# A change to a kernel

A Trainium2 kernel in raw Bass. Each change is traced through the code before it is run; then its result is given, and at the end why.

## The inputs

The reference program's inputs, by name, type and shape:

~~~text
x: float32 [8, 256, 1024]
condB_coeff: float32 [8]
itok_B_2_6: int32 [8]
mask_Bx4096x4096_ik1: int32 [8, 1024, 1024]
L0_cond_W: float32 [1024, 1024]
L0_cond_b: float32 [1024]
L1_cond_W_gate: float32 [2752, 1024]
L1_cond_W_up: float32 [2752, 1024]
L1_cond_W_down: float32 [1024, 2752]
L1_cond_A_gate: float32 [1, 16, 16, 1024]
L1_cond_B_gate: float32 [1, 16, 2752, 16]
L1_cond_A_up: float32 [1, 16, 16, 1024]
L1_cond_B_up: float32 [1, 16, 2752, 16]
L1_cond_A_down: float32 [1, 16, 16, 2752]
L1_cond_B_down: float32 [1, 16, 1024, 16]
~~~

## The kernel

This version passes the check below. Parts that the changes do not touch are left out, as marked.

~~~python
from contextlib import ExitStack
import numpy as np
import concourse.bass as bass
from concourse import mybir
P = 128
B, S, H, F, ADAPTERS, RANK = 8, 256, 1024, 2752, 16, 16
LORA_SCALE = 0.5
BLOCKS, HALVES = 2, 2
N = HALVES * S
HT = H // P
KQ = HT // 2
FT = -(-F // P)
HALF = F % P
# ... lines 14 to 19 stand in the diff
TR = 3 * R2
DR = 2 * RANK
S_RING, M_RING, S_BANKS = 4, 6, 6
G_RING, D_RING = 4, 8
D_RAW = 14
OT_RING, FX_RING, LW_RING, X1_RING, XIN_RING = 3, 6, 2, 3, 2
PRODUCTS = ["p1", "p5", "p6", "p3", "p7", "p2", "p4"]
FIRST_PRODUCTS = ["p1", "p2", "p5", "p6", "p3", "p7", "p4"]
ADDED = ["p5", "p6", "p3", "p7", "p2", "p4"]
FUSED = ["q1", "q2", "q3", "q4"]
# ... lines 30 to 32 left out
MOVING = {"p1": "b11", "p5": "t1", "p6": "t2", "p3": "b22", "p7": "t3", "p2": "b21", "p4": "t4",
# ... lines 34 to 40 left out
def pe_order():
    order = [("s", m) for m in range(2 * len(first_stage_order()))]
    for s in range(BLOCKS):
        order += [("g", s, 0, "p1"), ("g", s, 0, "p2")] + [("ta", s, k) for k in range(KQ)]
        order += [("g", s, 0, "p5")] + [("ta", s, k) for k in range(KQ, HT)]
        order += [("g", s, 0, u) for u in FIRST_PRODUCTS[3:]]
        for f in range(1, PAIRS):
            order += [("g", s, f, u) for u in PRODUCTS[:4]] + [("td", s, f - 1)]
            order += [("g", s, f, u) for u in PRODUCTS[4:]]
        order += [("g", s, PAIRS, u) for u in FUSED[:2]] + [("td", s, PAIRS - 1)]
# ... lines 51 to 62 stand in the diff
        order = pe_order()
        self.done = {key: i + 1 for i, key in enumerate(order)}
        self.items = [key for key in order if key[0] in ("g", "d", "l")]
        self.index = {key: n for n, key in enumerate(self.items)}
        self.first_tiles = first_stage_order()
        self.place_items()
# ... lines 69 to 77 left out
        for key in self.items:
# ... lines 79 to 83 left out
    def group(self, key):
        return key[:3] if key[0] in ("g", "l") else key[:4]
    def place_entries(self):
# ... lines 87 to 90 left out
        for key in self.items:
# ... lines 92 to 97 left out
            elif g[0] == "g" and g[2] == PAIRS:
                at = {u: (*g, u) for u in FUSED}
                names = {"a11": ("a", at["q1"]), "a12": ("a", at["q2"]), "sum": ("m", at["q3"]), "neg": ("m", at["q4"])}
            else:
                at = {u: (*g, u) for u in PRODUCTS}
# ... lines 103 to 122 left out
def build(nc, x, mask, coeff, w0, bias, wgu, wgu_half, wd, wd_left, a_gu, a_down, b_gu, b_down, idx, ident, own,
# ... lines 124 to 126 left out
    ds = bass.ds
    plan = Plan()
    at, done, slot_of, entry = plan.index, plan.done, plan.slot, plan.entry
# ... lines 130 to 136 left out
    with ExitStack() as ctx:
        def sb(stack, name, shape, dt):
            return stack.enter_context(nc.sbuf_tensor(name, shape, dt))
        def sem(name):
            return ctx.enter_context(nc.semaphore(name))
        def sems(name, n):
            return [sem(f"{name}{i}") for i in range(n)]
        act_t = sb(ctx, "act_t", [P, HALVES * N], f32r)
# ... lines 145 to 165 left out
        with ExitStack() as ring:
# ... lines 167 to 169 left out
            with ExitStack() as gate:
# ... lines 171 to 173 left out
                ot = sb(gate, "ot", [P, 2 * OT_RING, N], f32r)
# ... lines 175 to 184 left out
                t_up = [sb(gate, f"t_up{h}", [TR, N], f32r) for h in range(HALVES)]
                t_neg = sb(gate, "t_neg", [TR, N], f32r)
                b_w = sb(gate, "b_w", [TR, 2 * HALVES, P], f32r)
                ad_in = sb(gate, "ad_in", [P, 4, FT * RANK], f32)
                lw = sb(gate, "lw", [P, LW_RING * HALVES, P], f32r)
                b_in0 = sb(gate, "b_in0", [TR, 2 * HALVES, 2 * P], f32)
                with ExitStack() as early:
                    a_in = sb(early, "a_in", [P, 8, H // P * RANK], f32)
# ... lines 193 to 207 stand in the diff
        def slot_ap(t, key):
            if key[0] == "d":
                return t[:, slot_of[key], :]
            return wide(t, slot_of[key])
        def raw_ap(g, name):
            if g[0] == "g":
# ... lines 214 to 219 left out
        def opd_sem(seg, name, kp):
# ... lines 221 to 223 left out
        pe_done = sem("pe_done")
        coeff_in, ident_in, late_in, idx_in = sem("coeff_in"), sem("ident_in"), sem("late_in"), sem("idx_in")
        coeffs_ready = sem("coeffs_ready")
        x0_loaded, x_loaded = sems("x0_loaded", 2 * HT), sems("x_loaded", XIN_RING)
        xh_ready, xl_ready = sem("xh_ready"), sem("xl_ready")
        w_loaded, w_ident = sems("w_loaded", 2), sem("w_ident")
        m_loaded = sems("m_loaded", M_RING)
        sign_ready, m_ready, m_hi_ready, m_lo_ready = sem("sign_ready"), sem("m_ready"), sem("m_hi_ready"), sem("m_lo_ready")
        x1_made = sem("x1_made")
        x1_stored = sems("x1_stored", X1_RING)
        fx_loaded = sems("fx_loaded", FX_RING)
        form_t, form_h, form_l = sem("form_t"), sem("form_h"), sem("form_l")
        raw_loaded = sems("raw_loaded", D_RAW)
        s_made, hi_ready, lo_ready = sem("s_made"), sem("hi_ready"), sem("lo_ready")
        a_loaded, ad_loaded, b_loaded = sem("a_loaded"), sem("ad_loaded"), sems("b_loaded", 2)
        lw_h, lw_l = sem("lw_h"), sem("lw_l")
        bw_h, bw_l = sem("bw_h"), sem("bw_l")
        ta_low, ta_sum, ta_own, t_hi, t_top = (sem(n) for n in ("ta_low", "ta_sum", "ta_own", "t_hi", "t_top"))
        t_ready, t_neg_ready = sem("t_ready"), sem("t_neg_ready")
        copied, c_made, silu_made, a_made = sem("copied"), sem("c_made"), sem("silu_made"), sem("a_made")
        tm, ot_h, ot_l = sem("tm"), sem("ot_h"), sem("ot_l")
        ot_stored = sems("ot_stored", OT_RING)
# ... lines 246 to 252 stand in the diff
            return s * (PAIRS * per + fused) + per * f
        def c_count(s, f, name):
            if f == PAIRS:
                return pair_base(s, f, 2, 2) + {"c11": 1, "c12": 2}[name]
            return pair_base(s, f, 2, 2) + {"c12": 1, "c22": 2}[name]
        def copy_count(s, f, name):
            return pair_base(s, f, 3, 1) + {"p1": 1, "p5": 2, "p6": 3}[name]
        def silu_count(s, f, half):
            return pair_base(s, f, 2, 2) + (1 + half if f == PAIRS else 2 - half)
# ... lines 262 to 269 stand in the diff
            names = [(s, kp, n) for kp in range(KP) for n in KP_ENTRIES] + [(s, KP, "b12"), (s, KP, "b11")]
            for i, e in enumerate(names):
                slot = (i + 1) % OT_RING
                ot_index[e], ot_slot[e], ot_before[e] = len(ot_index), slot, slot_user.get(slot)
                slot_user[slot] = e
                ot_turn[e] = stored[slot]
                stored[slot] += e[1] < KP and e[2] != "b12"
        def tm_count(s, kp, name):
            return (s * KP + kp) * 4 + {"t1": 1, "t3": 2, "t2": 3, "t4": 4}[name]
# ... lines 279 to 286 stand in the diff
            return [sum(ot_slot[e] == i for e in ot_index if e[0] <= s and e[1] < KP and e[2] != "b12")
                    for i in range(OT_RING)]
        TD_TILE = {"b11": 0, "b12": 0, "b21": 1, "b22": 1}
        FORM = ([("b11", k) for k in range(KQ)] + [("b21", k) for k in range(KQ)] + [("t1", k) for k in range(KQ)]
                + [(n, k) for k in range(KQ) for n in ("b22", "t3", "t2", "t4")])
        form_index = {e: i for i, e in enumerate(FORM)}
# ... lines 293 to 308 left out
        def lw_use(key):
            _, s, i = key
# ... lines 311 to 324 left out
        def _(sp):
# ... lines 326 to 343 left out
            def weight_dma(g, name):
                if plan.entry_after[g, name]:
                    sp.wait_ge(lo_ready, plan.entry_after[g, name])
                quad = {"a11": 0, "a21": 1, "a22": 2, "a12": 3}.get(name)
                if g[0] == "l":
                    src = wd_left[g[2], :, :]
                elif g[0] == "d":
                    src = wd[g[2], g[3], quad, :, :]
                elif g[2] == PAIRS:
                    src = wgu_half[int(name == "a12"), :, :]
                else:
                    src = wgu[g[2], quad, :, :]
                sp.dma_start(raw_ap(g, name), src).then_inc(raw_loaded[plan.load_turn[g, name][0]], 16)
# ... lines 357 to 393 left out
            sp.wait_ge(pe_done, done["s", first_half_end])
            for s in range(BLOCKS):
# ... lines 396 to 399 left out
                if s:
                    sp.wait_ge(out_stored[0], 32 * s)
                    sp.wait_ge(pe_done, last_down(s - 1))
                else:
                    sp.wait_ge(pe_done, last_s)
                for name, o, h in fx_loads[:-4 * KQ]:
                    fx_dma(s, name)
                for k, name in enumerate(("a11", "a21", "a22", "a12")):
                    for e, o, h in fx_loads[4 * (k - KQ):4 * (k + 1 - KQ) or None]:
                        fx_dma(s, e)
                    weight_dma(("g", s, 1), name)
                for f in range(2, FT):
                    for name in (("a11", "a12") if f == PAIRS else ("a11", "a21", "a22", "a12")):
                        weight_dma(("g", s, f), name)
                for seg in range(SEGS):
# ... lines 415 to 423 stand in the diff
                pool.wait_ge(ot_l, ot_index[e] + 1)
                s, kp, name = e
                slot = ot_slot[e]
                pool.dma_start(ops_d[s, kp, STORED[name], :, :], ot[:, 2 * slot:2 * slot + 2, :].rearrange("p a n -> p (a n)")
                               ).then_inc(ot_stored[slot], 16)
            def load_a_gu(adapter):
                for b in range(4):
                    src = a_gu[ds(adapter[b], 1), :, :].rearrange("a p (m n) -> (a p) m n", m=2)
                    dst = a_in[:, :, :].rearrange("p (h m b) n -> p h m b n", m=2, b=HALVES)[:, b // 2, :, b % 2, :]
                    pool.dma_start(dst, src).then_inc(a_loaded, 16)
            def load_b_gu(adapter, c):
                for q in range(3):
                    for b in range(4):
                        r = q * R2 + b % 2 * RANK
                        pool.dma_start(b_in[c % 2][r:r + RANK, b // 2 * 2:b // 2 * 2 + 2, :],
                                       b_gu[ds(adapter[b], 1), :, :, 2 * P * c:2 * P * (c + 1)].rearrange(
                                           "a r g n -> (a r) g n")).then_inc(b_loaded[c % 2], 16)
            def load_a_down(adapter):
# ... lines 442 to 453 stand in the diff
                    at_op = opd_at(seg, name, kp, 0)
                    pool.dma_start(op_d[:, at_op:at_op + 2, :].rearrange("p a n -> p (a n)"),
                                   ops_d[s, seg * SEGK + kp, STORED[name], :, :]
                                   ).then_inc(opd_loaded[opd_sem(seg, name, kp)], 16)
            def load_acc(s, h):
                pool.dma_start(acc[:, h, :].rearrange("p (b n) -> p b n", n=N),
                               x1_d[s, h, :, :, :].rearrange("b p n -> p b n")).then_inc(acc_loaded[h], 16)
# ... lines 461 to 468 left out
            adapter = adapters(0)
            pool.wait_ge(pe_done, last_s)
            for i in range(X1_RING):
                pool.wait_ge(x1_stored[i], 16 * x1_store_counts(BLOCKS - 1)[i])
# ... lines 473 to 475 left out
            for s in range(BLOCKS):
# ... lines 477 to 484 left out
                pool.wait_ge(ot_l, ot_index[s, KP - 1, "t4"] + 1)
                load_acc(s, 1)
                pool.wait_ge(pe_done, done["g", s, PAIRS - 1, "p4"])
# ... lines 488 to 490 left out
                    pool.wait_ge(ot_stored[i], 16 * stores_upto(s)[i])
                load_acc(s, 0)
                for u in PRODUCTS[2:6]:
                    load_operand(s, 0, u)
                pool.wait_ge(pe_done, done["g", s, PAIRS, "q4"])
                load_operand(s, 0, PRODUCTS[6])
# ... lines 497 to 519 stand in the diff
                return nc.scalar.activation(o, i, ACT.Copy)
            def sign(m):
                s, o, b = chunks[m]
                act.wait_ge(m_loaded[m % M_RING], 16 * (m // M_RING + 1))
                nc.scalar.activation(m_raw[:, m % M_RING, :], m_raw_i[:, m % M_RING, :], ACT.Identity,
                                     bias=ncoeff[:, 4 * s + b:4 * s + b + 1], scale=coeff2[:, 4 * s + b:4 * s + b + 1]
                                     ).then_inc(sign_ready, 1)
            def matrix_hi(m):
                act.wait_ge(m_ready, m + 1)
                if m >= S_RING:
                    act.wait_ge(pe_done, done["s", m - S_RING])
                copy(m_hi[:, m % S_RING, :], m_raw[:, m % M_RING, :]).then_inc(m_hi_ready, 1)
            def x_hi(j):
# ... lines 533 to 542 left out
                copy(xs[s][:, 2 * k, h * N:(h + 1) * N], src).then_inc(xh_ready, 1)
            def finish_x1(q):
                s, o, h = tiles1[q]
                act.wait_ge(pe_done, done["s", 2 * q + 1])
# ... lines 547 to 550 left out
            def form_hi(s, name, k):
# ... lines 552 to 556 left out
                copy(op_b[:, op_at(name, k, 0), :], fx_ap(s, (name, k))).then_inc(form_h, 1)
            def lora_a(key):
                _, s, i = key
                use = lw_use(key)
                if use >= LW_RING:
                    act.wait_ge(pe_done, done[lw_keys[use - LW_RING]])
                r = use % LW_RING * HALVES
                if key[0] == "ta":
                    act.wait_ge(a_loaded, 16 * 4 * (s + 1))
                    dst = lw[:, r:r + 2, 0:2 * R2].rearrange("p h (m r) -> p h m r", r=RANK)
                    src = a_in[:, :, i * RANK:(i + 1) * RANK].rearrange("p (h m) r -> p h m r", h=HALVES)
                    copy(dst, src).then_inc(lw_h, 1)
                else:
                    act.wait_ge(ad_loaded, 16 * 4 * (s + 1))
                    dst = lw[:, r:r + 2, :].rearrange("p h (b q r) -> p (h b) q r", q=4, r=RANK)
                    src = ad_in[:, :, i * RANK:(i + 1) * RANK]
                    copy(dst[:, :, 0, :], src)
                    copy(dst[:, :, 1, :], src).then_inc(lw_h, 1)
            def lora_b(s, f):
                c = f // 2
                act.wait_ge(b_loaded[c % 2], 16 * 12 * b_turn(s, c))
                if f:
                    act.wait_ge(pe_done, done["g", s, f - 1, "p4"])
                elif s:
                    act.wait_ge(pe_done, last_left(s - 1))
                copy(b_w[:, :, :], b_in[c % 2][:, :, f % 2 * P:(f % 2 + 1) * P]).then_inc(bw_h, 1)
            def prep(key):
                if plan.slot_free[key]:
# ... lines 585 to 593 stand in the diff
                    return
                g, name = plan.group(key), WEIGHT[key[-1]]
                if name in ("s2", "s3"):
                    src = raw_ap(g, {"s2": "a11", "s3": "a21"}[name])
                else:
                    src = raw_ap(g, name)
                if (g, name) in plan.made:
                    act.wait_ge(s_made, plan.made[g, name])
# ... lines 602 to 604 left out
                copy(slot_ap(hi, key), src).then_inc(hi_ready, 1)
            def operand_hi(e, src):
                if ot_before[e]:
                    s, kp, name = ot_before[e]
                    if kp == KP:
                        act.wait_ge(pe_done, last_left(s))
                    elif name in TD_TILE:
                        act.wait_ge(pe_done, done["td", s, 2 * kp + TD_TILE[name]])
                    if ot_turn[e]:
                        act.wait_ge(ot_stored[ot_slot[e]], 16 * ot_turn[e])
                copy(ot[:, 2 * ot_slot[e], :], src).then_inc(ot_h, 1)
            def form_t_gu(s):
                act.wait_ge(pe_done, done["ta", s, HT - 1])
                for n, half in enumerate((1, 0)):
                    low, t = ((u2, a32[:, 0, :]), (g1, g2))[n]
                    copy(low[0:2 * R2, :], ps[6 + half][2 * R2:4 * R2, :]).then_inc(ta_low, 1)
                    act.wait_ge(ta_own, 2 * (2 * s + n + 1))
                    for dst, r in ((t_gate[half], 0), (t_up[half], R2)):
                        copy(dst[R2:2 * R2, :], t[r:r + R2, :]).then_inc(t_hi, 1)
                act.wait_ge(t_ready, 4 * s + 2)
                nc.scalar.activation(t_neg[:, :], t_up[1][:, :], ACT.Copy, scale=-1.0).then_inc(t_neg_ready, 1)
            def store(s, hp, u):
                row, half = {"p3": (0, 1), "p7": (1, 1), "p2": (0, 0), "p4": (1, 0)}[u]
                h, cols = 2 * hp + row, slice(half * N, (half + 1) * N)
                act.wait_ge(d_added, d_count(s, SEGS - 1, hp, u))
                act.dma_start(out[s, h, :, cols], acc[:, h, cols]).then_inc(out_stored[h], 16)
            def seed_down(key):
                _, s, seg, hp, u = key
                n = seg * HP + hp
                g = s * SEGS * HP + n
                act.wait_ge(pe_done, done[key])
                if n == 0:
                    act.wait_ge(silu_made, silu_count(s, PAIRS - 1, 0))
                elif n == 1:
                    act.wait_ge(c_made, c_count(s, PAIRS, "c11"))
                else:
                    act.wait_ge(d_added, (g - 2) * len(ADDED) + ADDED.index("p2") + 1)
                copy(ps[3 * (g % 2) + 2][:, :], ps[3 * (g % 2)][:, :]).then_inc(d_seeded, 1)
            def form_t_down(s):
                act.wait_ge(pe_done, done["td", s, PAIRS])
                for half in range(HALVES):
                    n = HALVES * s + half
                    if n:
                        act.wait_ge(td_ready, 2 * n)
                    for b in range(2):
                        r, cols = 2 * DR * b, slice(b * S, (b + 1) * S)
                        nc.scalar.activation(td_w[r:r + DR, 0, cols], ps[6 + half][r + DR:r + 2 * DR, cols], ACT.Copy,
                                             scale=LORA_SCALE).then_inc(td_low, 1)
                    act.wait_ge(td_sum, 2 * (n + 1))
                    copy(td_h[:, :], td_w[0:DR, 1, :]).then_inc(td_hi, 1)
            def evict(key):
                _, s, f, u = key
# ... lines 657 to 791 left out
        def _(dve):
            def sub(o, a, b):
                return nc.vector.tensor_tensor(o, a, b, ALU.subtract)
            def add(o, a, b):
                return nc.vector.tensor_tensor(o, a, b, ALU.add)
            def mult(o, a, b):
                return nc.vector.tensor_tensor(o, a, b, ALU.mult)
            def form_matrix(m):
                s, o, b = chunks[m]
                w = s * HT + o
                if b == 0:
                    dve.wait_ge(w_loaded[w % 2], 16 * (w // 2 + 1))
                    tile = w_in[:, w % 2, o * P:(o + 1) * P]
                    add(tile, tile, ident_sb[:, :]).then_inc(w_ident, 1)
                    dve.wait_ge(w_ident, w + 1)
                dve.wait_ge(sign_ready, m + 1)
                add(m_raw[:, m % M_RING, :], m_raw[:, m % M_RING, :], w_in[:, w % 2, :]).then_inc(m_ready, 1)
            def matrix_lo(m):
                dve.wait_ge(m_hi_ready, m + 1)
                sub(m_lo[:, m % S_RING, :], m_raw[:, m % M_RING, :], m_hi[:, m % S_RING, :]).then_inc(m_lo_ready, 1)
            def x_lo(j):
# ... lines 813 to 815 left out
                cols = slice(h * N, (h + 1) * N)
                sub(xs[s][:, 2 * k + 1, cols], src, xs[s][:, 2 * k, cols]).then_inc(xl_ready, 1)
            def form_make(s, name, k):
# ... lines 819 to 823 left out
                if name == "t1":
                    loaded("t1b")
                    end = sub(own_ap, own_ap, fx_ap(s, ("t1b", k)))
                elif name == "t3":
                    loaded("b22")
                    end = sub(own_ap, fx_ap(s, ("b22", k)), own_ap)
                elif name == "t2":
                    dve.wait_ge(form_t, form_t_count(s, "t3", k))
                    end = add(own_ap, fx_ap(s, ("t3", k)), own_ap)
                else:
                    dve.wait_ge(form_t, form_t_count(s, "t2", k))
                    end = sub(own_ap, own_ap, fx_ap(s, ("t2", k)))
                end.then_inc(form_t, 1)
# ... lines 837 to 840 left out
            def lora_a(key):
                _, s, i = key
                r = lw_use(key) % LW_RING * HALVES
                dve.wait_ge(lw_h, lw_use(key) + 1)
                if key[0] == "ta":
                    tile = lw[:, r:r + 2, :].rearrange("p h (q m r) -> p h q m r", q=2, r=RANK)
                    src = a_in[:, :, i * RANK:(i + 1) * RANK].rearrange("p (h m) r -> p h m r", h=HALVES)
                    sub(tile[:, :, 1, :, :], src, tile[:, :, 0, :, :]).then_inc(lw_l, 1)
                else:
# ... lines 850 to 852 left out
                    sub(tile[:, :, 3, :], src, tile[:, :, 1, :]).then_inc(lw_l, 1)
            def lora_b(s, f):
                dve.wait_ge(bw_h, s * FT + f + 1)
                q = slice(R2, 2 * R2)
                sub(b_w[q, :, :], b_in[f // 2 % 2][q, :, f % 2 * P:(f % 2 + 1) * P], b_w[q, :, :]).then_inc(bw_l, 1)
            def raw_in(g, name):
                cell, turn = plan.load_turn[g, name]
# ... lines 860 to 867 stand in the diff
                if first == "sum":
                    add(raw_ap(g, "sum"), raw_in(g, "a11"), raw_in(g, "a12")).then_inc(s_made, 1)
                    dve.wait_ge(lo_ready, plan.entry_after[g, "neg"])
                    nc.vector.tensor_scalar(raw_ap(g, "neg"), raw_ap(g, "a11"), -1.0, None, ALU.mult).then_inc(s_made, 1)
                    return
                add(raw_ap(g, "s1"), raw_in(g, "a21"), raw_in(g, "a22")).then_inc(s_made, 1)
                sub(raw_ap(g, "a21"), raw_in(g, "a11"), raw_ap(g, "a21")).then_inc(s_made, 1)
            def make_second(g):
                dve.wait_ge(s_made, plan.made[g, "s3"])
                dve.wait_ge(lo_ready, at[(*g, "p1")] + 1)
                sub(raw_ap(g, "a11"), raw_ap(g, "s1"), raw_ap(g, "a11")).then_inc(s_made, 1)
                dve.wait_ge(s_made, plan.made[g, "s2"])
                if plan.entry_after[g, "s4"]:
                    dve.wait_ge(lo_ready, plan.entry_after[g, "s4"])
                sub(raw_ap(g, "s4"), raw_in(g, "a12"), raw_ap(g, "a11")).then_inc(s_made, 1)
            def prep(key):
                g, n = plan.group(key), at[key]
                if key[0] == "l":
                    h = key[2]
                    dve.wait_ge(hi_ready, n + 1)
                    high, tile = wide(hi, slot_of[key]), wide(lo, slot_of[key]).rearrange("p (b n) -> p b n", n=P)
# ... lines 889 to 895 stand in the diff
                        make_second(g)
                    name = WEIGHT[key[-1]]
# ... lines 898 to 904 stand in the diff
                slot = 2 * ot_slot[e]
                sub(ot[:, slot + 1, :], src, ot[:, slot, :]).then_inc(ot_l, 1)
            def form_t_gu(s):
                for n, half in enumerate((1, 0)):
                    low, t = ((u2, a32[:, 0, :]), (g1, g2))[n]
                    m = 2 * s + n
                    dve.wait_ge(ta_low, m + 1)
                    add(t[0:2 * R2, :], ps[6 + half][0:2 * R2, :], low[0:2 * R2, :]).then_inc(ta_sum, 1)
                    dve.wait_ge(ta_sum, m + 1)
                    for b in range(2):
                        cols = slice(b * S, (b + 1) * S)
# ... lines 916 to 918 left out
                    for i, (dst, r) in enumerate(((t_gate[half], 0), (t_up[half], R2))):
                        nc.vector.tensor_copy(dst[0:R2, :], t[r:r + R2, :]).then_inc(t_top, 1)
                        dve.wait_ge(t_top, 2 * m + i + 1) if r == 0 else dve.wait_ge(t_hi, 2 * m + 2)
                        sub(dst[2 * R2:3 * R2, :], t[r:r + R2, :], dst[r:r + R2, :]).then_inc(t_ready, 1)
            def form_t_down(s):
                for half in range(HALVES):
                    n = HALVES * s + half
                    dve.wait_ge(td_low, 2 * (n + 1))
                    for b in range(2):
                        r, cols = 2 * DR * b, slice(b * S, (b + 1) * S)
                        nc.vector.scalar_tensor_tensor(
                            out=td_w[0:DR, 1, cols], in0=ps[6 + half][r:r + DR, cols], scalar=LORA_SCALE,
                            in1=td_w[r:r + DR, 0, cols], op0=ALU.mult, op1=ALU.add).then_inc(td_sum, 1)
                    dve.wait_ge(td_sum, 2 * (n + 1))
# ... lines 933 to 936 left out
                    for r in (HALF, HALF + DR):
                        nc.vector.scalar_tensor_tensor(
                            out=act_t[r:r + DR, half * N:(half + 1) * N], in0=td_h[:, :], scalar=pick[:, 1:2],
                            in1=td_w[0:DR, 0, :], op0=ALU.mult, op1=ALU.add).then_inc(td_ready, 1)
            def evict(key):
                _, s, f, u = key
                x_ps, y_ps, z_ps = ps[3 * (f % 2)], ps[3 * (f % 2) + 1], ps[3 * (f % 2) + 2]
# ... lines 944 to 952 left out
                elif u == "p3":
                    dve.wait_ge(pe_done, done[key])
                    dve.wait_ge(copied, copy_count(s, f, "p6"))
# ... lines 956 to 959 left out
                    add(g2[:, :], u2c[:, :], y_ps[:, :]).then_inc(c_made, 1)
                elif u == "p7":
                    dve.wait_ge(pe_done, done[key])
                    dve.wait_ge(copied, copy_count(s, f, "p5"))
                    add(u2[:, :], x_ps[:, :], p5c[:, :]).then_inc(c_made, 1)
# ... lines 965 to 974 left out
                if u == "p4":
                    dve.wait_ge(pe_done, done[key])
# ... lines 977 to 981 left out
                    mult(a32[:, 0, :], g1[:, :], x_ps[:, :]).then_inc(a_made, 1)
                    operand_lo((s, kp, ("b11", "b21")[f % 2]), a32[:, 0, :])
                    dve.wait_ge(a_made, a_count(s, f, 0))
                    if f % 2:
                        dve.wait_ge(ot_l, ot_index[s, kp, "b21"] + 1)
                        sub(a32[:, 1, :], a_odd[:, :], a32[:, 1, :]).then_inc(tm, 1)
                        sub(t_sum[:, :], a_odd[:, :], t_sum[:, :]).then_inc(tm, 1)
                        dve.wait_ge(tm, tm_count(s, kp, "t2"))
                        sub(a32[:, 0, :], a32[:, 0, :], t_sum[:, :]).then_inc(tm, 1)
                    elif f < PAIRS - 1:
                        sub(t_sum[:, :], a32[:, 1, :], a32[:, 0, :]).then_inc(tm, 1)
                    lora_b(s, f + 1)
                if u in ("q2", "q4"):
                    half = int(u == "q4")
                    gate, silu, first, second = ((g1, u2, p1c, z_ps), (g2, p5c, p1c, y_ps))[half]
                    dve.wait_ge(pe_done, done[key])
                    dve.wait_ge(copied, copy_count(s, f, "p1"))
                    add(gate[:, :], first[:, :], second[:, :]).then_inc(c_made, 1)
                    dve.wait_ge(c_made, c_count(s, f, ("c11", "c12")[half]))
                    dve.wait_ge(silu_made, silu_count(s, f, half))
                    mult(a32[0:HALF, 0, :], silu[HALF:P, :], gate[HALF:P, :]).then_inc(a_made, 1)
                    dve.wait_ge(a_made, a_count(s, f, half))
                    dve.wait_ge(a21_h, HALVES * s + half + 1)
                    cols = slice(half * N, (half + 1) * N)
                    sub(act21[HALF:P, cols], a32[0:HALF, 0, :], act21[0:HALF, cols]).then_inc(a21_l, 1)
                    if u == "q2":
                        lora_a(("td", s, PAIRS))
            def add_down(key):
                _, s, seg, hp, u = key
                g = (s * SEGS + seg) * HP + hp
                x_ps, y_ps, z_ps = ps[3 * (g % 2)], ps[3 * (g % 2) + 1], ps[3 * (g % 2) + 2]
                bank = {"p5": y_ps, "p3": y_ps, "p2": z_ps}.get(u, x_ps)
                row, half = {"p5": (1, 1), "p6": (0, 1), "p3": (0, 1), "p7": (1, 1), "p2": (0, 0),
# ... lines 1015 to 1035 stand in the diff
            dve.wait_ge(ident_in, 16)
            form_matrix(0)
            for k in range(HT):
                if k == HT // 2:
                    form_matrix(1)
                x_lo(k)
# ... lines 1042 to 1066 left out
            for key in plan.items:
                if key[0] == "g" and key[2:] == (0, "p1"):
                    s = key[1]
                    for k in range(KQ):
                        form_lo(s, "b11", k)
                    for k in range(2):
                        lora_a(("ta", s, k))
                    for k in range(KQ):
                        form_lo(s, "b21", k)
                    if s:
                        for h in range(HT):
# ... lines 1078 to 1089 stand in the diff
                if key[0] == "g" and key[2:] == (0, "p1"):
                    form_make(s, "t1", 0)
                    for k in range(1, KQ):
                        form_make(s, "t1", k)
                        form_lo(s, "t1", k - 1)
                    form_lo(s, "t1", KQ - 1)
# ... lines 1096 to 1110 left out
        def _(pe):
            mm = nc.tensor.matmul
            def mm_new(dst, weight, v, start=False, stop=False):
                return mm(dst, weight, v, start=start, stop=stop)
            def mm_on(dst, weight, v, start=False, stop=False):
                return mm(dst, weight, v, start=False, stop=stop, skip_group_check=True)
            def stage0(m):
# ... lines 1118 to 1122 left out
                mm_to = mm_on if m % 2 else mm_new
                cols, dst = slice(b * S, (b + 1) * S), ps[q % S_BANKS][:, m % 2 * S:(m % 2 + 1) * S]
                for k in range(HT):
# ... lines 1126 to 1130 left out
                    end = mm_to(dst, m_lo[:, slot, w], xs[s][:, 2 * k, cols], stop=k == HT - 1)
                end.then_inc(pe_done, 1)
            def gate_up(s, f, u):
                key = ("g", s, f, u)
                x_ps, y_ps, z_ps = ps[3 * (f % 2)], ps[3 * (f % 2) + 1], ps[3 * (f % 2) + 2]
                dst = {"p5": y_ps, "p3": y_ps, "p2": z_ps, "q2": z_ps, "q3": y_ps, "q4": y_ps}.get(u, x_ps)
                first = u in ("p1", "p5", "q1", "q2", "q3")
                mm_to = mm_new if first else mm_on
                if u == "p1" and f == 0 and s:
                    pe.wait_ge(d_added, d_count(s - 1, SEGS - 1, HP - 1, "p4"))
# ... lines 1141 to 1147 left out
                if u in ("p6", "p2"):
                    pe.wait_ge(copied, copy_count(s, f, "p1"))
# ... lines 1150 to 1156 left out
                high, low, name = slot_ap(hi, key), slot_ap(lo, key), MOVING[u]
# ... lines 1158 to 1164 left out
                for k in range(KQ):
# ... lines 1166 to 1180 left out
                    end = mm_to(dst[:, :], low[:, w], op_b[:, i, :], stop=k == KQ - 1)
                end.then_inc(pe_done, 1)
            def a_gate_up(s, k):
# ... lines 1184 to 1189 left out
                for half in range(HALVES):
                    tiles = [op_at(n, k % KQ, low) for n in names[half] for low in range(2)]
                    for i in tiles:
                        end = mm(ps[6 + half][:, :], lw_ap(("ta", s, k), half), op_b[:, i, :],
                                 start=k == 0 and i == tiles[0], stop=k == HT - 1 and i == tiles[-1])
                end.then_inc(pe_done, 1)
            def a_down_act(s, f):
# ... lines 1197 to 1200 left out
                if f == PAIRS:
                    pe.wait_ge(a21_l, HALVES * (s + 1))
                    for half in range(HALVES):
                        end = mm(ps[6 + half][:, :], lw_ap(key, half), act21[:, half * N:(half + 1) * N],
                                 start=False, stop=True)
                    end.then_inc(pe_done, 1)
                    return
                top, low = ("b11", "b12") if f % 2 == 0 else ("b21", "b22")
                pe.wait_ge(ot_l, ot_index[s, f // 2, top] + 1)
                for half, name in enumerate((top, low)):
                    slot = 2 * ot_slot[s, f // 2, name]
                    for i in (slot, slot + 1):
                        end = mm(ps[6 + half][:, :], lw_ap(key, half), ot[:, i, :], start=f == 0 and i == slot,
                                 stop=False)
                end.then_inc(pe_done, 1)
            def down(s, seg, hp, u):
                key = ("d", s, seg, hp, u)
                g = (s * SEGS + seg) * HP + hp
                x_ps, y_ps, z_ps = ps[3 * (g % 2)], ps[3 * (g % 2) + 1], ps[3 * (g % 2) + 2]
                dst = {"p5": y_ps, "p3": y_ps, "p2": z_ps}.get(u, x_ps)
                first = u in ("p1", "p5")
                mm_to = mm_new if first else mm_on
                if u in ("p6", "p2"):
                    pe.wait_ge(d_seeded, g + 1)
                elif u in ("p3", "p7", "p4"):
                    pe.wait_ge(d_added, d_count(s, seg, hp, {"p3": "p5", "p7": "p6", "p4": "p7"}[u]))
                elif g % (SEGS * HP) > 1:
                    reader = {"p1": "p4", "p5": "p3"}[u]
                    pe.wait_ge(d_added, (g - 2) * len(ADDED) + ADDED.index(reader) + 1)
                elif g % (SEGS * HP) == 0:
                    if u == "p1":
                        pe.wait_ge(a_made, a_count(s, PAIRS - 1, 0))
                    else:
                        pe.wait_ge(c_made, c_count(s, PAIRS - 1, "c12"))
                elif u == "p1":
# ... lines 1236 to 1243 stand in the diff
                    if hp == 0:
                        pe.wait_ge(opd_loaded[opd_sem(seg, name, kp)], 16 * opd_turn(s, seg))
                    w, i = slice(kp * P, (kp + 1) * P), opd_at(seg, name, kp, 0)
                    mm_to(dst[:, :], high[:, w], op_d[:, i, :], start=first and kp == 0)
                    mm_to(dst[:, :], high[:, w], op_d[:, i + 1, :])
# ... lines 1249 to 1277 stand in the diff
def kernel(x, condB_coeff, itok_B_2_6, mask_Bx4096x4096_ik1, L0_cond_W, L0_cond_b, L1_cond_W_gate, L1_cond_W_up,
           L1_cond_W_down, L1_cond_A_gate, L1_cond_B_gate, L1_cond_A_up, L1_cond_B_up, L1_cond_A_down,
           L1_cond_B_down):
    import concourse.bacc as bacc
    from concourse.bass_utils import run_bass_kernel_spmd
    def pad_f(a, axis, before=0):
        zeros = np.zeros_like(np.take(a, range(HALF), axis))
        full, half = np.split(a, [F - HALF], axis)
# ... lines 1286 to 1328 left out
~~~

## The check

Each version is built for the chip and then run in the instruction-level simulator with its race detector on. The run must end, and the outputs must be finite and agree with the reference within bounds. A version can fail by a data race, a semaphore race, a deadlock, NaN or inf, wrong values, a read of memory that it has not written, or a refusal by the build. The simulator fills memory that was never written with NaN and refuses most reads of bytes that still belong to an earlier tile. The race detector takes semaphore waits and drains, with what follows from them, as order. Queue order serves between TensorE's matmuls and transposes, except in the row-tile case below; on another engine it does not order a compute instruction's write after an earlier compute instruction's read, whatever the distance. It also counts as data races, when nothing orders them, two engines on one PSUM bank and 32-partition quadrant, reads included; two matmuls from different row tiles of one tiling mode into one bank and quadrant; and two Pool instructions in which different Q7 cores both read or both write the same 16 partitions, the cores being counted from each operand's start partition. A wait on an engine's compute instruction covers its earlier compute instructions. Most reads of SBUF or PSUM bytes last written under another tensor's name are refused, padding included.

## Change 1, to the kernel above

~~~diff
--- before.py
+++ after.py
@@ -14,6 +14,7 @@
 PAIRS = F // P
 KP = PAIRS // 2
 SEGS, SEGK = 5, 2
+LEFT_SEG = 1
 HP = HT // 2
 assert 2 * HALF == P and FT == PAIRS + 1 and SEGS * SEGK == KP
 R2 = HALVES * RANK
@@ -51,12 +52,12 @@
         order += [("g", s, PAIRS, u) for u in FUSED[2:]]
         for seg in range(SEGS):
             for hp in range(HP):
-                order += [("d", s, seg, hp, u) for u in PRODUCTS[:4]]
-                if seg == 0 and hp == 0:
-                    order += [("td", s, PAIRS)]
-                order += [("d", s, seg, hp, u) for u in PRODUCTS[4:]]
-            if seg == 0:
-                order += [("l", s, h) for h in range(HT)]
+                for u in PRODUCTS:
+                    if u == "p7" and (seg, hp) == (0, 0):
+                        order += [("td", s, PAIRS)]
+                    if u in ("p7", "p4") and seg == LEFT_SEG:
+                        order += [("l", s, 2 * hp + int(u == "p4"))]
+                    order += [("d", s, seg, hp, u)]
     return order
 class Plan:
     def __init__(self):
@@ -193,15 +194,14 @@
                 b_in1 = sb(gate, "b_in1", [TR, 2 * HALVES, 2 * P], f32)
                 b_in = [b_in0, b_in1]
             with ExitStack() as down:
-                with ExitStack() as before:
-                    sb(before, "pad_bd", [P, 40 * 256], f32)
-                    bd_in = sb(before, "bd_in", [P, 4, H], f32)
                 op_d = sb(down, "op_d", [P, 2 * 7 * SEGK * 2, N], f32r)
                 sb(down, "a20_slots", [P, HALVES * 2, N], f32r)
                 acc = sb(down, "acc", [P, HT, HALVES * N], f32)
                 act21 = sb(down, "act21", [P, HALVES * N], f32r)
                 td_w = sb(down, "td_w", [P, 2, N], f32)
                 td_h = sb(down, "td_h", [DR, N], f32r)
+                sb(down, "pad_lw", [P, LW_RING * HALVES, P], f32)
+                bd_in = sb(down, "bd_in", [P, 2, 4, 2 * P], f32)
         ps = [ctx.enter_context(nc.psum_tensor(f"ps{i}", [P, N], f32)) for i in range(8)]
         def wide(t, slot):
             return t[:, 2 * slot:2 * slot + 2, :].rearrange("p a n -> p (a n)")
@@ -246,7 +246,7 @@
         a21_h, a21_l = sem("a21_h"), sem("a21_l")
         td_low, td_sum, td_pick, td_hi, td_ready = (sem(n) for n in ("td_low", "td_sum", "td_pick", "td_hi", "td_ready"))
         opd_loaded = sems("opd_loaded", 28)
-        acc_loaded, bd_loaded = sems("acc_loaded", HT), sem("bd_loaded")
+        acc_loaded, bd_loaded = sems("acc_loaded", HT), sems("bd_loaded", 2)
         d_added, left_added, out_stored = sem("d_added"), sem("left_added"), sems("out_stored", HT)
         d_seeded = sem("d_seeded")
         def pair_base(s, f, per, fused):
@@ -262,8 +262,10 @@
         a_count = silu_count
         def d_count(s, seg, hp, u):
             return ((s * SEGS + seg) * HP + hp) * len(ADDED) + ADDED.index(u) + 1
-        def left_count(s, h, half):
-            return (s * HT + h) * HALVES + half + 1
+        def left_count(s, hp):
+            return s * HP + hp + 1
+        def bd_turn(s, hp):
+            return s * (HP // 2) + hp // 2 + 1
         ot_index, ot_slot, ot_before, ot_turn = {}, {}, {}, {}
         stored, slot_user = [0] * OT_RING, {}
         for s in range(BLOCKS):
@@ -279,8 +281,6 @@
         def b_turn(s, c):
             chunks_of = [sum(1 for i in range(FT // 2) if i % 2 == par) for par in range(2)]
             return s * chunks_of[c % 2] + c // 2 + 1
-        def left_bank(h, half):
-            return ps[(0, 6, 3)[h % 3] + half]
         def odd_or_even(f):
             return a_odd[:, :] if f % 2 else a32[:, 1, :]
         def stores_upto(s):
@@ -415,9 +415,9 @@
                     for hp in range(HP):
                         for name in ("a11", "a21", "a22", "a12"):
                             weight_dma(("d", s, seg, hp), name)
-                    if seg == 0:
-                        for h in range(HT):
-                            weight_dma(("l", s, h), "a")
+                        if seg == LEFT_SEG:
+                            for h in (2 * hp, 2 * hp + 1):
+                                weight_dma(("l", s, h), "a")
         @block.gpsimd
         def _(pool):
             def store_entry(e):
@@ -442,12 +442,15 @@
                 for b in range(4):
                     pool.dma_start(ad_in[:, b, :], a_down[ds(adapter[b], 1), :, :].rearrange("a p n -> (a p) n")
                                    ).then_inc(ad_loaded, 16)
-            def load_b_down(adapter):
+            def load_b_down(adapter, s, hp):
+                if hp > 1:
+                    pool.wait_ge(lo_ready, at["l", s, 2 * hp - 3] + 1)
                 for q in range(2):
                     for b in range(4):
                         r = TR + q * RANK
-                        pool.dma_start(bd_in[r:r + RANK, b, :], b_down[ds(adapter[b], 1), :, :].rearrange(
-                            "a r n -> (a r) n")).then_inc(bd_loaded, 16)
+                        pool.dma_start(bd_in[r:r + RANK, hp % 2, b, :],
+                                       b_down[ds(adapter[b], 1), :, 2 * P * hp:2 * P * (hp + 1)].rearrange(
+                                           "a r n -> (a r) n")).then_inc(bd_loaded[hp % 2], 16)
             def load_operand(s, seg, u):
                 name = MOVING[u]
                 for kp in range(SEGK):
@@ -497,23 +500,27 @@
                 pool.wait_ge(a21_l, HALVES * (s + 1))
                 for h in range(2, HT):
                     load_acc(s, h)
-                load_b_down(adapter)
-                for u in PRODUCTS[2:]:
+                for u in PRODUCTS[:3]:
                     load_operand(s, 1, u)
-                pool.wait_ge(lo_ready, at["l", s, HT - 1] + 1)
-                for u in PRODUCTS[:2]:
+                load_b_down(adapter, s, 0)
+                for u in PRODUCTS[3:]:
                     load_operand(s, 1, u)
-                if s < BLOCKS - 1:
+                load_b_down(adapter, s, 1)
+                for seg in range(2, SEGS):
+                    for u in PRODUCTS:
+                        pool.wait_ge(pe_done, done["d", s, seg - 2, HP - 1, u])
+                        load_operand(s, seg, u)
+                        if seg == 2 and u in ("p6", "p7"):
+                            load_b_down(adapter, s, 2 + int(u == "p7"))
+                    if seg > 2 or s == BLOCKS - 1:
+                        continue
                     adapter = adapters(s + 1)
+                    pool.wait_ge(lo_ready, at["l", s, HT - 1] + 1)
                     pool.wait_ge(bw_l, (s + 1) * FT)
                     load_a_gu(adapter)
                     load_b_gu(adapter, 0)
                     pool.wait_ge(td_ready, 2 * HALVES * (s + 1))
                     load_a_down(adapter)
-                for seg in range(2, SEGS):
-                    for u in PRODUCTS:
-                        pool.wait_ge(pe_done, done["d", s, seg - 2, HP - 1, u])
-                        load_operand(s, seg, u)
         @block.scalar
         def _(act):
             def copy(o, i):
@@ -585,9 +592,10 @@
                     act.wait_ge(pe_done, plan.slot_free[key])
                 if key[0] == "l":
                     _, s, h = key
-                    act.wait_ge(bd_loaded, 16 * 8 * (s + 1))
+                    hp, cols = h // 2, slice(h % 2 * P, (h % 2 + 1) * P)
+                    act.wait_ge(bd_loaded[hp % 2], 16 * 8 * bd_turn(s, hp))
                     tile = wide(lo, slot_of[key]).rearrange("p (b n) -> p b n", n=P)
-                    copy(tile[TR:P, :, :], bd_in[TR:P, :, h * P:(h + 1) * P])
+                    copy(tile[TR:P, :, :], bd_in[TR:P, hp % 2, :, cols])
                     cell, turn = plan.load_turn[plan.group(key), "a"]
                     act.wait_ge(raw_loaded[cell], 16 * turn)
                     copy(wide(hi, slot_of[key])[:, 0:2 * P], raw_ap(plan.group(key), "a")).then_inc(hi_ready, 1)
@@ -860,8 +868,6 @@
                 dve.wait_ge(raw_loaded[cell], 16 * turn)
                 return raw_ap(g, name)
             def make_first(g):
-                if g[0] == "l":
-                    return
                 first = "sum" if g[0] == "g" and g[2] == PAIRS else "s1"
                 if plan.entry_after[g, first]:
                     dve.wait_ge(lo_ready, plan.entry_after[g, first])
@@ -889,7 +895,8 @@
                     src = raw_ap(g, "a")
                     for b in range(4):
                         sub(tile[0:HALF, b, :], src[0:HALF, P:2 * P], high[0:HALF, P:2 * P])
-                    sub(tile[HALF:TR, :, :], bd_in[TR:P, :, h * P:(h + 1) * P], tile[TR:P, :, :])
+                    cols = slice(h % 2 * P, (h % 2 + 1) * P)
+                    sub(tile[HALF:TR, :, :], bd_in[TR:P, h // 2 % 2, :, cols], tile[TR:P, :, :])
                     sub(high[:, 2 * P:3 * P], src[:, 0:P], high[:, 0:P]).then_inc(lo_ready, 1)
                 else:
                     if key[-1] == "p5":
@@ -898,7 +905,7 @@
                     dve.wait_ge(hi_ready, n + 1)
                     src = raw_ap(g, {"s2": "a11", "s3": "a21"}.get(name, name))
                     sub(slot_ap(lo, key), src, slot_ap(hi, key)).then_inc(lo_ready, 1)
-                if n + 1 < len(plan.items) and plan.group(plan.items[n + 1]) != g:
+                if n + 1 < len(plan.items) and plan.items[n + 1][-1] in ("p1", "q1"):
                     make_first(plan.group(plan.items[n + 1]))
             def operand_lo(e, src):
                 dve.wait_ge(ot_h, ot_index[e] + 1)
@@ -1015,21 +1022,18 @@
                              "p4": (1, 0)}[u]
                 if seg == 0 and u in ("p5", "p6"):
                     dve.wait_ge(acc_loaded[2 * hp + row], 16 * (s + 1))
-                dve.wait_ge(pe_done, done[key])
+                dve.wait_ge(pe_done, done["l", s, 2 * hp] if (seg, u) == (LEFT_SEG, "p3") else done[key])
                 if d_count(s, seg, hp, u) > 1:
                     dve.wait_ge(d_added, d_count(s, seg, hp, u) - 1)
-                if (seg, hp, u) == (1, 0, "p5"):
-                    dve.wait_ge(left_added, left_count(s, HT - 1, HALVES - 1))
+                if (seg, u) == (LEFT_SEG + 1, "p5"):
+                    dve.wait_ge(left_added, left_count(s, hp))
                 dst = acc[:, 2 * hp + row, half * N:(half + 1) * N]
                 add(dst, dst, bank[:, :]).then_inc(d_added, 1)
-            def add_left(key):
-                _, s, h = key
-                dve.wait_ge(pe_done, done[key])
-                for half in range(HALVES):
-                    dst = acc[:, h, half * N:(half + 1) * N]
-                    if h == 0 and half == 0:
-                        dve.wait_ge(d_added, d_count(s, 0, HP - 1, "p4"))
-                    add(dst, dst, left_bank(h, half)[:, :]).then_inc(left_added, 1)
+            def add_left(s, hp):
+                dve.wait_ge(pe_done, done["l", s, 2 * hp + 1])
+                dve.wait_ge(d_added, d_count(s, LEFT_SEG, hp, "p7"))
+                dst = acc[:, 2 * hp + 1, N:2 * N]
+                add(dst, dst, ps[6 + hp % 2][:, :]).then_inc(left_added, 1)
             dve.wait_ge(coeff_in, 16)
             nc.vector.tensor_scalar(coeff2[:, :], coeff_sb[:, :], 2.0, None, ALU.mult)
             nc.vector.tensor_scalar(ncoeff[:, :], coeff_sb[:, :], -1.0, None, ALU.mult).then_inc(coeffs_ready, 1)
@@ -1078,12 +1082,14 @@
                             dve.wait_ge(out_stored[h], 32 * s)
                 if key[0] == "g":
                     evict(key)
-                elif key[0] == "d" and key[4] != "p1":
+                elif key[0] == "d" and key[4] != "p1" and (key[2], key[4]) != (LEFT_SEG, "p3"):
                     add_down(key)
-                elif key[0] == "d":
-                    pass
-                else:
-                    add_left(key)
+                elif key[0] == "l":
+                    _, s, h = key
+                    if h % 2:
+                        add_left(s, h // 2)
+                    else:
+                        add_down(("d", s, LEFT_SEG, h // 2, "p3"))
                 while ready < len(plan.items) and plan.slot_free[plan.items[ready]] <= done[key]:
                     prep(plan.items[ready])
                     ready += 1
@@ -1236,8 +1242,6 @@
                     pe.wait_ge(copied, copy_count(s, PAIRS, "p1"))
                 else:
                     pe.wait_ge(c_made, c_count(s, PAIRS, "c12"))
-                if (seg, hp, u) == (1, 0, "p1"):
-                    pe.wait_ge(left_added, left_count(s, HT - 2, HALVES - 1))
                 pe.wait_ge(lo_ready, at[key] + 1)
                 high, low, name = slot_ap(hi, key), slot_ap(lo, key), MOVING[u]
                 for kp in range(SEGK):
@@ -1249,29 +1253,29 @@
                     end = mm_to(dst[:, :], low[:, w], op_d[:, i, :], stop=kp == SEGK - 1)
                 end.then_inc(pe_done, 1)
             def left(s, h):
-                key = ("l", s, h)
+                key, hp = ("l", s, h), h // 2
+                g = (s * SEGS + LEFT_SEG) * HP + hp
+                x_ps, y_ps, z_ps = ps[3 * (g % 2)], ps[3 * (g % 2) + 1], ps[3 * (g % 2) + 2]
                 if h == 0:
-                    pe.wait_ge(d_added, d_count(s, 0, HP - 2, "p4"))
-                elif h == 1:
-                    pe.wait_ge(td_sum, 2 * HALVES * (s + 1))
-                elif h == 2:
-                    pe.wait_ge(d_added, d_count(s, 0, HP - 1, "p4"))
-                else:
-                    pe.wait_ge(left_added, left_count(s, h - 3, HALVES - 1))
+                    pe.wait_ge(td_ready, 2 * HALVES * (s + 1))
                 pe.wait_ge(lo_ready, at[key] + 1)
                 high, low = wide(hi, slot_of[key]), wide(lo, slot_of[key])
-                for half in range(HALVES):
-                    dst, i = left_bank(h, half), 2 * ot_slot[s, KP, ("b11", "b12")[half]]
-                    mm(dst[:, :], high[:, 0:P], ot[:, i, :], start=True, stop=False)
-                    mm(dst[:, :], high[:, 0:P], ot[:, i + 1, :], start=False, stop=False)
-                    mm(dst[:, :], high[:, 2 * P:3 * P], ot[:, i, :], start=False, stop=False)
-                    if h == 0 and half == 0:
-                        pe.wait_ge(td_ready, 2 * HALVES * (s + 1))
-                    mm(dst[:, :], high[:, P:2 * P], act21[:, half * N:(half + 1) * N], start=False, stop=False)
+                for half, dst in ((1, ps[6 + hp % 2] if h % 2 else y_ps), (0, x_ps if h % 2 else z_ps)):
+                    mm_to = mm_new if h % 2 and half else mm_on
+                    if h % 2 == 0 and half == 0:
+                        pe.wait_ge(d_seeded, g + 1)
+                    elif h % 2 and half == 0:
+                        pe.wait_ge(d_added, d_count(s, LEFT_SEG, hp, "p7"))
+                    elif h % 2 and hp > 1:
+                        pe.wait_ge(left_added, left_count(s, hp - 2))
+                    i = 2 * ot_slot[s, KP, ("b11", "b12")[half]]
+                    mm_to(dst[:, :], high[:, 0:P], ot[:, i, :], start=h % 2 == 1 and half == 1)
+                    mm_to(dst[:, :], high[:, 0:P], ot[:, i + 1, :])
+                    mm_to(dst[:, :], high[:, 2 * P:3 * P], ot[:, i, :])
+                    mm_to(dst[:, :], high[:, P:2 * P], act21[:, half * N:(half + 1) * N])
                     for b in range(2):
                         cols, v = slice(half * N + b * S, half * N + (b + 1) * S), 2 * half + b
-                        end = mm(dst[:, b * S:(b + 1) * S], low[:, v * P:(v + 1) * P], act_t[:, cols], start=False,
-                                 stop=b == 1)
+                        end = mm_to(dst[:, b * S:(b + 1) * S], low[:, v * P:(v + 1) * P], act_t[:, cols], stop=b == 1)
                 end.then_inc(pe_done, 1)
             for key in pe_order():
                 {"s": stage0, "g": gate_up, "ta": a_gate_up, "td": a_down_act, "d": down, "l": left}[key[0]](*key[1:])
~~~

### Trace

1. Hunks in order.
 - `LEFT_SEG = 1` is added.
 - `pe_order` moves "l" items out of the end of seg 0 into seg 1.
 - SBUF: old `bd_in` and `pad_bd` go. `pad_lw` and a two-slot `bd_in` [P, 2, 4, 256] come after `td_h`.
 - `bd_loaded` becomes two semaphores. `left_count(s, hp)` and `bd_turn` change. `left_bank` goes.
 - SP loads "l" weights per hp. `load_b_down` works per hp. Pool loads are reordered.
 - ACT and DVE prep of "l" read the new slices. The `make_first` trigger changes.
 - `add_down` and `add_left` change. The DVE dispatch changes.
 - PE `down` loses one wait. `left` writes y, z, x and ps6/ps7.

2. Constants: PAIRS=21, KP=10, HT=8, HP=4, HALF=64, TR=96. A seg 1 group now runs p1, p5, p6, p3, l(2hp), p7, p2, l(2hp+1), p4. SP issues the four d quads, then l 2hp and l 2hp+1, which is the order of first use. Placement of cells and slots (lines 69 to 97) is left out, so whether it handles interleaved wide items cannot be read.

3. Is the sum right? Row 0 half 1 is x at p6 plus y at p3. `left` with even h accumulates half 1 into y after p3, and half 0 into z before p2, whose add goes to (0,0). Odd h puts half 0 into x before p4, whose add goes to (1,0), and half 1 into ps[6+hp%2], added by `add_left` into `acc[:, 2*hp+1, N:2*N]`. x is read for (0,1) at p6 and for (1,1) at p7. The left term enters x only after `d_count(..., "p7")`, so it is not counted twice. Each quadrant gets its left term once.

4. Do the `has_written` bits allow accumulation? y's bits come from p5's start and x's from p1's. z is seeded by an ACT copy, which the Trainium skill's PSUM page says leaves the bits alone. p2 accumulates onto the same z with the same flag, and no start has cleared z since matmuls last wrote all 512 columns. The even-h half 0 matmuls meet set bits just as p2 does. For ps6/ps7, `start=h % 2 == 1 and half == 1` opens the bank over the full width with `mm_new`. The narrower low matmuls add onto set bits.

5. PSUM conflicts, group g=4 (hp 0). y: PE p3 waited for the p5 add. The DVE p3 add now waits `done["l", s, 0]`, so no DVE read meets PE in y. z: `d_seeded` g+1=5 is waited before the half 0 write. x: half 0 of l1 waits for the p7 add. p2 is added from z, which is not written again until the seed of g+2, and that waits on the p2 add. Group 6's p5 waits on the p3 add of group 4, which now follows l0. Closed.

6. ps6 and ps7: the old `td_sum` wait is gone. l0 now waits `td_ready` at 4(s+1) up front. DVE posts that after its own ps6/ps7 reads, which follow `td_low` from ACT, so both readers are covered. hp 2 and 3 wait `left_count(s, hp-2)`, giving 1 and 2 for s=0. For s=1, seg 2 p5 of s=0 waited `left_added`, and PE later waits for `d_added` of the last group, which covers the old reads.

7. acc order: `add_left` waits for p7, the last writer of (1,1) in that group. The next writer is seg 2 p5, which waits `left_count(s, hp)`. Final value for s=0 is 4, for s=1 it is 8. Stores wait on seg 4 adds, later still.

8. Could PE and DVE deadlock? DVE skips p3, waits for l even, adds p3, then handles p7. PE reaches l even without needing the p3 add, and of the adds p7 waits only on the p6 add. During the skipped p3 DVE may prep an item freed by p3. It blocks on `hi_ready` until ACT sees PE finish p3, and p3 needs only work already issued. That closes.

9. `bd_in` turns: hp 0 and 2 use semaphore 0, with targets 128 and 256 at s=0 and 384 and 512 at s=1. hp 1 and 3 use semaphore 1 alike. The hp 2 load first waits `lo_ready` for l1, and hp 3 waits for l3. Those DVE subs follow ACT's copies through `hi_ready`, so both readers and both earlier waits are finished. At s=1 the first loads follow the wait for l7 of s=0. There is no semaphore race.

10. Pool cycle? At seg 2, Pool waits for `done["d", s, 0, 3, "p6"]`, then l1's `lo_ready`. l1 needs only hp 0 data and seg 1 operands, all issued earlier. The hp 3 load needs l3, which uses hp 1 data. ACT's prep of l4 could block on hp 2, but l4 is about 26 items after seg 0's last p6 and the ring holds 8 narrow cells. The wait for l7 before `load_a_gu` sits before seg 3 loads, which PE does not need until seg 2 is done. `adapter` is reassigned only after hp 2 and 3 loads.

11. SBUF overlays. `pad_lw` is 2048 bytes, the size of `lw`, whose td tile is still read in seg 0. `bd_in` is 8192 bytes, matching `b_in0` (4096) plus `a_in` or `b_in1` (4096). Down now sums to 172 KiB. The gate's left-out lines prevent checking the start, but the sizes fit `pad_lw` over `lw`. Then `bd_in` shares bytes only on partitions 96 to 127, where `b_in` has no rows. `a_in` was last read for the ta items, before the `done[... "q4"]` and `a21_l` waits. `a_in` for s+1 is loaded after l7's `lo_ready`. `ad_in` (5632 bytes) lies in `td_w`/`td_h` (6144), whose last use posts `td_ready`.

12. Old `bd_in` bytes: operands p1 and p5 of seg 1 no longer wait for l7. The former reader has moved. The last earlier user left is `op_b`, finished by q4. The kept `ot` tiles are under `a20_slots`. The new DMA has shape [16, 256] on each side, all legal.

13. `make_first` fires when the next item ends in p1 or q1. After l0 the next is p7 and it does not fire. After p4 it does, once per group, as needed before p1. An "l" key ends in an integer, so no false match.

14. Forecast: no fault shows in the printed lines. The riskiest new access is the odd left write into x_ps between DVE's p7 read and p4, closed by `pe.wait_ge(d_added, d_count(s, LEFT_SEG, hp, "p7"))`. The residual doubt is the left-out planner and overlay offsets.

Verdict before the run: it passes the check (chance of passing: 77 in 100).

### Result

The version passed the check. It also gave the right result on a Trainium2 chip.

## Why change 1 passed

A near version failed with a data race:

~~~text
RaceCondition: Single-core race (core 0)
WRITE(bd_in) without proper synchronization with prior op READ(lw) which is PE instruction #3606, but this WRITE is only synchronized with PE instructions through #3581. The current op is SDMA packets on SWDGE queue 0 (qPoolDynamic) engines 0,1,2,3,4,5,6,7,8,9,10,11,12,13,14,15 (#271 on engine 0).
Prior Instruction I-16241 :  PE Matmult wait:S[a21_l]>=2 out=[dt.float32@ps6_set:[[512, 128], [1, 512]]] in=[dt.float32r@act21_set:[[1024, 128], [1, 512]], dt.float32r@lw_set+256:[[512, 128], [1, 128]]] start_tensor_calc=False stop_tensor_calc=True tile_size=(128, 128) tile_position=(0, 0) 
[cut]
~~~

From that version to this one:

~~~diff
--- before.py
+++ after.py
@@ -201,4 +201,5 @@
                 td_w = sb(down, "td_w", [P, 2, N], f32)
                 td_h = sb(down, "td_h", [DR, N], f32r)
+                sb(down, "pad_lw", [P, LW_RING * HALVES, P], f32)
                 bd_in = sb(down, "bd_in", [P, 2, 4, 2 * P], f32)
         ps = [ctx.enter_context(nc.psum_tensor(f"ps{i}", [P, N], f32)) for i in range(8)]
~~~

The place where this could break most easily is the memory under `bd_in`. Before the first `load_b_down(adapter, s, 0)`, Pool waits for `q4` and then `a21_l >= HALVES * (s + 1)`, which is 2 at s=0. The PE matmuls of `("td", s, PAIRS)` wait for that same value, so they and the DMA become free together. They read `lw_ap(key, half)` in seg 0, and no printed Pool wait before the load covers them.

`pad_lw` is [P, 4, 128] f32, 2048 bytes per partition, the size of `lw`. It moves `bd_in` past the bytes of `lw`, and nothing writes the pad.

Without that line `bd_in` starts 2048 bytes lower. The near run's message names the pair: WRITE(bd_in) against the READ(lw) of PE #3606, a matmul into ps6 with `wait:S[a21_l]>=2`, while the DMA was ordered with PE only through #3581. The single differing line removes the shared bytes, so no wait is needed. The old kernel placed `bd_in` behind `pad_bd`, 40960 bytes up in the area later used by `op_d`, likely away from `lw`.

The rule is in the check and the message: a write and another engine's access to the same bytes under two tensor names still need a wait or drain, or what follows from them, between them. This version also gave the right result on a chip; the near version's chip result is not run.

The trace in hindsight. The forecast was right. Step 11 decided it: it matched `pad_lw` at 2048 bytes with `lw`, "whose td tile is still read in seg 0". It did not spell out that the load's `a21_l` wait leaves that read uncovered, and step 14 ranked the x bank as the riskiest place instead.

Recounted: down sums to 172 KiB, `ad_in` takes 5632 bytes against 6144 for `td_w` plus `td_h`, and the `bd_loaded` targets are 128, 256, 384 and 512.

Steps 2, 10, 11 and 12 lean on the left-out planner, ring or start offsets; the place of the kept `ot` tiles is a guess. The passing run settles the planner and overlay doubts for the simulator, and the chip result agrees.

To carry over. When a staging buffer moves or is loaded earlier in overlaid SBUF, add up the offsets, list each earlier tensor on those bytes, and check that the load's waits cover its last reader. A wait that this reader itself waits for does not cover it.
